# A change to a kernel

A Trainium2 kernel in raw Bass. Each change is traced through the code before it is run; then its result is given, and at the end why.

## The inputs

From the reference program:

~~~python
kernel_name = 'mk_xattn_ffn_d2_seqx_r4_788ec7'
~~~

The reference program's inputs, by name, type and shape:

~~~text
x: float32 [32, 128, 512]
ctx_2048: float32 [32, 128, 512]
L0_xattn_w: float32 [512]
L0_xattn_u: float32 [512]
L0_ffn_Wa: float32 [512, 1536]
L0_ffn_Wp: float32 [512, 512]
L0_ffn_w_std: float32 [16]
L0_ffn_w_rec: float32 [16]
L1_xattn_Wi: float32 [1536, 16]
L1_xattn_bi: float32 [16]
L1_xattn_Wf: float32 [1536, 16]
L1_xattn_bf: float32 [16]
L1_xattn_ln_scale: float32 [512]
L1_ffn_gate_w: float32 [512, 32]
L1_ffn_w_gate: float32 [32, 512, 192]
L1_ffn_w_up: float32 [32, 512, 192]
L1_ffn_w_down: float32 [32, 192, 512]
~~~

## The kernel

This version passes the check below. Parts that the changes do not touch are left out, as marked.

~~~python
from contextlib import ExitStack
import concourse.bass as bass
from concourse import mybir
F32 = mybir.dt.float32
BF16 = mybir.dt.bfloat16
F16 = mybir.dt.float16
U32 = mybir.dt.uint32
U16 = mybir.dt.uint16
ALU = mybir.AluOpType
ACT = mybir.ActivationFunctionType
AX = mybir.AxisListType
P = 128
# ... lines 13 to 16 left out
def build(nc, x, ctx_in, small, eye, fixed, fixed_half, gate_rows, Wa, Wp, ln_scale, gate_w, w_gate, w_up, w_down, out,
          NB=None, NE=None):
    B, T, D = x.shape
# ... lines 20 to 24 left out
    E = gate_w.shape[1]
    INTER = w_gate.shape[2]
    I2 = INTER - P
    CAP = 2 * (B * T * 8 // E)
    assert T == P and H == 16 and DH == 32 and KC == 4 and E == 32 and INTER == 192
    nb, ne = NB or B, NE or E
# ... lines 31 to 34 left out
    SLOTS = E * CAP
# ... lines 36 to 40 left out
    with ExitStack() as whole:
# ... lines 42 to 45 left out
        ps = whole.enter_context(nc.psum_tensor("ps", [P, 8, 512], F32))
        counts = sbw("counts", [P, E], U32)
# ... lines 48 to 72 left out
        with ExitStack() as ctx:
            def sb(name, shape, dt=F32):
                return ctx.enter_context(nc.sbuf_tensor(name, shape, dt))
            def once(name):
                return ctx.enter_context(nc.semaphore(name))
# ... lines 78 to 91 left out
            identb, ustrict = half_t[:, 0:P], half_t[:, P:2 * P]
            mask_ts = half_t[:, 2 * P:6 * P].rearrange("p (a t) -> p a t", a=4)
# ... lines 94 to 119 left out
            gw = sb("gw", [P, KC, E])
# ... lines 121 to 193 left out
            er = sb("er", [P, E])
            top = sb("top", [P, 8])
            er2 = sb("er2", [P, E])
            sel = sb("sel", [P, E])
            selb = sb("selb", [P, E], BF16)
            selacc = sb("selacc", [P, E], BF16)
            s8 = sb("s8", [P, 1])
            r8 = sb("r8", [P, 1])
            slot1 = sb("slot1", [P, E])
            trash = sb("trash", [P, 1])
            tok_f = sb("tok_f", [P, 1])
            kept = sb("kept", [P, E])
            key = sb("key", [P, E])
            key2 = sb("key2", [P, E])
            key3 = sb("key3", [P, E])
# ... lines 209 to 213 left out
            junk = sb("junk", [P, 8, E])
            pos = sb("pos", [P, E])
# ... lines 216 to 218 left out
            cntf = sb("cntf", [P, E])
# ... lines 220 to 223 left out
            dve_step = sem("dve_step")
# ... lines 225 to 264 left out
            k_copy_ready = once("k_copy_ready")
# ... lines 266 to 273 left out
            exps0_ready = once("exps0_ready")
# ... lines 275 to 286 left out
            q_ps = once("q_ps")
# ... lines 288 to 300 left out
            row_sums_ps = once("row_sums_ps")
# ... lines 302 to 313 left out
            exp_log_d2_ready_for_pe = once("exp_log_d2_ready_for_pe")
            exp_log_d0_ready = once("exp_log_d0_ready")
            rstd1_ready = once("rstd1_ready")
            project_ps = once("project_ps")
            xn_high_ready = once("xn_high_ready")
            head_squares_ready = once("head_squares_ready")
            sum_sizes_ready = once("sum_sizes_ready")
            router_ps = once("router_ps")
            vT_copy_ready = once("vT_copy_ready")
            weigh_cc_ready = once("weigh_cc_ready")
            weigh_gg_ready = once("weigh_gg_ready")
            router_exp_ready = once("router_exp_ready")
            router_exp_ready_for_dve = once("router_exp_ready_for_dve")
            head_rstd_ready = once("head_rstd_ready")
            scores_ps = once("scores_ps")
            wkv_inverse_ready = once("wkv_inverse_ready")
            places_ps = once("places_ps")
            forget_log_ready = once("forget_log_ready")
            second_residual_ready = once("second_residual_ready")
            y_turn_ps = once("y_turn_ps")
            make_keys_ready = once("make_keys_ready")
            rstd3_ready = once("rstd3_ready")
            weighted_v_ps = once("weighted_v_ps")
            row_sum_inverse_ready = once("row_sum_inverse_ready")
            pair_weights_ready = once("pair_weights_ready")
            exp_k_ready = once("exp_k_ready")
            past_weights_ready = once("past_weights_ready")
            head_norm_ready = once("head_norm_ready")
# ... lines 342 to 347 stand in the diff
            exps1_ready = once("exps1_ready")
            hold_ctx_ready = once("hold_ctx_ready")
            hold_ctx_ready_for_pool = once("hold_ctx_ready_for_pool")
            first_residual_ready = once("first_residual_ready")
            first_residual_ready_for_sp = once("first_residual_ready_for_sp")
            ctx_turn_ps = once("ctx_turn_ps")
            log_var1_ready = once("log_var1_ready")
            matched_weights_ready = once("matched_weights_ready")
            stabiliser_ready = once("stabiliser_ready")
            dve_step2 = once("dve_step2")
            KT_BANK = 1
            CT_BANK = 6
            YT_BANK = 1
            XN_BANK = 7
            Q_BANK = 7
            K_BANK = 2
            V_BANK = 5
            S_BANK = 0
            NM_BANK = 4
            SUM_BANK = 7
            O_BANK = 3
            PR_BANK = 5
            QT_BANK = 5
            G_BANK = 5
            WG_BANK = 6
            LD_BANK = 4
            QK_BANK = 0
            VC_BANK = 7
# ... lines 376 to 380 left out
            PL_BANK = 5
# ... lines 382 to 400 left out
            def scale(j, n, w_):
                return scl[:, j, n, :].unsqueeze(2).to_broadcast([P, H, w_])
# ... lines 403 to 474 left out
            def _(pool):
# ... lines 476 to 490 left out
                def clear_scratch():
# ... lines 492 to 495 left out
                    pool.iota(slot1[:, :], pattern=[[CAP // P, E]], base=1, channel_multiplier=0,
# ... lines 497 to 514 left out
                def make_pairs(earlier=None):
# ... lines 516 to 528 left out
                    done(pool.tensor_copy(pair[:, :, 0], tok_f[:, :].to_broadcast([P, 8])))
# ... lines 530 to 540 left out
                def make_keys():
# ... lines 542 to 545 left out
                    pool.tensor_scalar(kept[:, :], pos[:, :], float(CAP), None, ALU.is_lt)
                    pool.tensor_scalar(key3[:, :], pos[:, :], 0.5 - P / 2, 1.0 / P, ALU.add, ALU.mult)
                    done(pool.tensor_scalar(key2[:, :], pos[:, :], float(COLS), None, ALU.mult))
# ... lines 549 to 554 left out
                def spread_sums():
                    return pool.tensor_tensor(Rt[:, :, :], nx[:, :].unsqueeze(1).to_broadcast([P, 4, T]),
                                              hot[:, :].unsqueeze(2).to_broadcast([P, 4, T]), ALU.mult)
# ... lines 558 to 575 left out
                def step(j, on, at=None):
# ... lines 577 to 626 left out
                    if on(4):
                        pool.wait_ge(take_places_ready, 1)
                        pool.sem_inc(take_places_ready, -1)
# ... lines 630 to 663 left out
            def _(act):
# ... lines 665 to 738 left out
                def router_exp():
                    return act.activation(er[:, :], ps[:, R_BANK, 0:E], ACT.Exp, bias=nmx[:, :])
# ... lines 741 to 744 left out
                def q_copy():
                    return act.activation(flat(qs), ps[:, Q_BANK, :], ACT.Copy, scale=1.0 / WSC)
# ... lines 747 to 750 left out
                def k_copy():
                    return act.activation(flat(ks), ps[:, K_BANK, :], ACT.Copy, scale=1.0 / WSC)
# ... lines 753 to 773 left out
                def exps1():
                    return act.activation(flat(pT[:, 1, :, :]), ps[:, S_BANK + 1, :], ACT.Exp)
                def exps3():
                    return act.activation(flat(pT[:, 3, :, :]), ps[:, S_BANK + 3, :], ACT.Exp)
                def exps2():
                    return act.activation(flat(pT[:, 2, :, :]), ps[:, S_BANK + 2, :], ACT.Exp)
                def exps0():
                    return act.activation(flat(pT[:, 0, :, :]), ps[:, S_BANK + 0, :], ACT.Exp)
# ... lines 782 to 803 left out
                def step(j, on, at=None):
# ... lines 805 to 859 left out
                        max_copy()
                        sum_sizes().then_inc(sum_sizes_ready, 1)
                    if on(2):
                        act.wait_ge(act_step, 1)
                        act.sem_inc(act_step, -1)
                        rstd2()
                    if on(1):
                        act.wait_ge(hold_ctx_ready, 1)
                        act.sem_inc(hold_ctx_ready, -1)
                        act.sem_inc(hold_ctx_ready_for_pool, 1)
                    if on(0):
                        vT_copy().then_inc(vT_copy_ready, 1)
                    if at == 0:
                        split_rows(1, rows_scaled, rows_split)
                        split_rows(2, rows_scaled_pool, rows_split)
                        high_v_weights()
                    if at == 1:
                        high_p_weights()
                    if on(2):
                        minus_mean2().then_inc(act_step, 1)
                    if on(4):
                        act.wait_ge(router_max_ready, 1)
                        act.sem_inc(router_max_ready, -1)
                        router_exp().then_inc(router_exp_ready, 1)
                    if on(2):
                        act.wait_ge(act_step, 1)
                        act.sem_inc(act_step, -1)
                        norm_shift2().then_inc(act_step, 1)
# ... lines 888 to 897 stand in the diff
                        log_head_var().then_inc(act_step, 1)
# ... lines 899 to 904 stand in the diff
                        k_copy().then_inc(k_copy_ready, 1)
                    if on(2):
                        act.wait_ge(query_turn_ps, 1)
                        act.sem_inc(query_turn_ps, -1)
                        qT_copy().then_inc(qT_copy_ready, 1)
                    if on(0):
                        act.wait_ge(add_past_weights_ready, 1)
                        act.sem_inc(add_past_weights_ready, -1)
                        log_denominators().then_inc(act_step, 1)
                    if on(2):
                        act.wait_ge(gates_ps, 1)
                        act.sem_inc(gates_ps, -1)
                        gates_copy().then_inc(gates_copy_ready, 1)
                    if on(0):
                        act.wait_ge(act_step, 1)
                        act.sem_inc(act_step, -1)
                        wkv_inverse().then_inc(wkv_inverse_ready, 1)
                    if on(2):
                        act.wait_ge(centre_ps, 1)
                        act.sem_inc(centre_ps, -1)
                        centred_copy()
                        act.wait_ge(whole_gates_ps, 1)
                        act.sem_inc(whole_gates_ps, -1)
                        forget_size().then_inc(act_step, 1)
                        act.wait_ge(act_step, 1)
                        act.sem_inc(act_step, -1)
                        forget_exp().then_inc(act_step, 1)
                    if on(1):
# ... lines 933 to 939 left out
                    if on(1):
# ... lines 941 to 943 left out
                        exps1().then_inc(exps1_ready, 1)
                        exps3()
                        exps2()
                        exps0().then_inc(exps0_ready, 1)
# ... lines 948 to 963 left out
                    if on(1):
                        act.wait_ge(row_sums_ps, 1)
                        act.sem_inc(row_sums_ps, -1)
# ... lines 967 to 1003 left out
            def _(pe):
# ... lines 1005 to 1012 left out
                def head_product(j, bank):
                    def part(w_, k, c):
                        return w_[:, k, j, 4 * c:4 * c + 4, :].rearrange("p h d -> p (h d)")
                    for k in (0, 1, 3, 2):
                        for w_ in (wqkh, wqkl):
                            for c in range(4):
                                pe.matmul(ps[:, bank, c * T:(c + 1) * T], part(w_, k, c), xnh[:, k, :],
                                          start=(k == 0 and w_ is wqkh and c == 0), stop=False, skip_group_check=True)
                    for k in (0, 1, 3, 2):
                        for c in range(4):
                            m = pe.matmul(ps[:, bank, c * T:(c + 1) * T], part(wqkh, k, c), xnl[:, k, :],
                                          start=False, stop=True, skip_group_check=True)
                    return m
                def keep_busy(bank, n):
                    for _ in range(n):
                        pe.matmul(ps[:, bank, :], identb[:, :], mask_ts[:, :, :].rearrange("p a t -> p (a t)"),
                                  start=True, stop=True)
                def masks(bank, mask):
                    for q_ in range(4):
                        for r in range(4):
                            i = slice(32 * ((q_ + r) % 4), 32 * ((q_ + r) % 4) + 32)
                            pe.matmul(ps[32 * q_:32 * q_ + 32, bank + r, :], identb[i, i],
                                      mask[i, r, :].unsqueeze(1).to_broadcast([32, 4, T]),
                                      start=True, stop=False, skip_group_check=True)
# ... lines 1037 to 1043 left out
                        m = pe.matmul(ps[:, PR_BANK, :], ol[:, k, :], wph[:, k, :], start=False, stop=(k == KC - 1))
                    return m
                def ctx_turn():
                    return turn(CT_BANK, lambda c: ct[:, c * P:(c + 1) * P])
                def head_sums():
                    for c in range(4):
                        for r in range(4):
                            m = pe.matmul(ps[32 * r:32 * r + 32, HT_BANK, c * T:(c + 1) * T], vc[:, 4 * c + r, :],
                                          cm[:, r, c, :], start=True, stop=True)
                    return m
                def xn_turn():
                    return turn(XN_BANK, lambda c: xn[:, c * P:(c + 1) * P])
                def k_turn():
                    return turn(KT_BANK, lambda c: kn[:, c * P:(c + 1) * P])
                def max_back():
                    return pe.transpose(ps[:, EN_BANK, 0:P], efm[:, :], ident[:, :])
                def heads_back():
                    for c in range(4):
                        o = (c % 2) * 4 * (DH + 1)
                        m = pe.matmul(ps[:, HB_BANK + c // 2, o:o + 4 * (DH + 1)], hT[:, c, :],
                                      bmat[:, :, :].rearrange("p r e -> p (r e)"), start=True, stop=True)
                    return m
                def router():
                    for k in range(KC):
                        m = pe.matmul(ps[:, R_BANK, 0:E], zT[:, k, :], gw[:, k, :], start=(k == 0), stop=(k == KC - 1))
                    return m
                def q():
                    return head_product(0, Q_BANK)
                def k():
# ... lines 1073 to 1080 stand in the diff
                                          ks[32 * r:32 * r + 32, c, :], start=False, stop=True, skip_group_check=True)
                    return m
                def gates():
                    for j in range(2):
                        for k in range(KC):
                            m = pe.matmul(ps[32 * k:32 * k + 32, G_BANK, 0:T], wg[:, j, k, :], (qT, kT2)[j][:, k, :],
                                          start=(j == 0), stop=(j == 1))
                    return m
                def centre():
                    for c in range(4):
                        m = pe.matmul(ps[:, VC_BANK, c * P:(c + 1) * P], kT2[:, c, :], cmat[:, :], start=True, stop=True)
                    return m
                def places():
                    pe.matmul(ps[:, PL_BANK, 0:E], ustrict[:, :], selb[:, :], start=True, stop=False)
                    return pe.matmul(ps[:, PL_BANK, 0:E], onesb[:, :], selacc[:, :], start=False, stop=True)
                def whole_gates():
                    for n in range(2):
                        m = pe.matmul(ps[:, WG_BANK, n * T:(n + 1) * T], gsel[:, n, :], gates_part[:, :], start=True, stop=True)
                    return m
                def max_turn():
                    return pe.transpose(ps[:, NM_BANK, 0:T], nm[:, :], ident[:, :])
                def scores_turned():
                    masks(S_BANK, mask_st)
                    for c in range(4):
                        for r in range(4):
                            m = pe.matmul(ps[:, S_BANK + r, c * T:(c + 1) * T], ks[32 * r:32 * r + 32, c, :],
                                          qs[32 * r:32 * r + 32, c, :], start=False, stop=False, skip_group_check=True)
                    return m
                def minus_max():
                    for c in range(4):
                        for r in range(4):
                            m = pe.matmul(ps[:, S_BANK + r, c * T:(c + 1) * T], pick[32 * r:32 * r + 32, c, :],
                                          nmT[32 * r:32 * r + 32, :], start=False, stop=True, skip_group_check=True)
# ... lines 1114 to 1122 left out
                def row_sums():
                    for r in range(4):
                        m = pe.matmul(ps[32 * r:32 * r + 32, SUM_BANK, :], onesf[:, 0:DH],
                                      pT[:, r, :, :].rearrange("p c t -> p (c t)"), start=True, stop=True)
                    return m
# ... lines 1128 to 1134 left out
                def log_d():
                    masks(LD_BANK, mask_st)
                    for r in range(4):
                        m = pe.matmul(ps[:, LD_BANK + r, :], Lt[32 * r:32 * r + 32, :],
                                      Rt[32 * r:32 * r + 32, :, :].rearrange("p c t -> p (c t)"),
                                      start=False, stop=True, skip_group_check=True)
# ... lines 1141 to 1147 left out
                def step(j, on, at=None):
# ... lines 1149 to 1187 left out
                        xn_turn().then_inc(xn_turn_ps, 1)
                    if on(0):
                        pe.wait_ge(key_norm_ready, 1)
                        pe.sem_inc(key_norm_ready, -1)
                        k_turn().then_inc(k_turn_ps, 1)
                    if on(3):
                        pe.wait_ge(efm_part_ready, 1)
                        pe.sem_inc(efm_part_ready, -1)
                        max_back()
                        pe.wait_ge(hT_copy_ready, 1)
                        pe.sem_inc(hT_copy_ready, -1)
                        heads_back().then_inc(heads_back_ps, 1)
                    if on(4):
                        router().then_inc(router_ps, 1)
                    if at == 1:
                        pe.wait_ge(wts_scaled, 2)
                        pe.sem_inc(wts_scaled, -2)
                    if on(1):
                        pe.wait_ge(xn_low_ready, 1)
                        pe.sem_inc(xn_low_ready, -1)
                        q().then_inc(q_ps, 1)
                    if on(4):
                        pe.wait_ge(router_exp_ready, 1)
                        pe.sem_inc(router_exp_ready, -1)
                        pe.sem_inc(router_exp_ready_for_dve, 1)
                    if on(1):
                        k().then_inc(k_ps, 1)
                    if on(2):
# ... lines 1216 to 1229 stand in the diff
                        pe.sem_inc(qT_copy_ready, -1)
                        pe.wait_ge(spread_ctx_ready_for_pe, 1)
                        pe.sem_inc(spread_ctx_ready_for_pe, -1)
                        gates().then_inc(gates_ps, 1)
                        centre().then_inc(centre_ps, 1)
                    if on(4):
                        pe.wait_ge(choose_ready, 1)
                        pe.sem_inc(choose_ready, -1)
                    if on(2):
                        pe.wait_ge(gates_copy_ready, 1)
                        pe.sem_inc(gates_copy_ready, -1)
                    if on(4):
                        places().then_inc(places_ps, 1)
                    if on(2):
                        whole_gates().then_inc(whole_gates_ps, 1)
                    if on(1):
                        keep_busy(4, 2)
                        pe.wait_ge(row_max_ready, 1)
                        pe.sem_inc(row_max_ready, -1)
                        max_turn().then_inc(max_turn_ps, 1)
                        scores_turned()
                    if on(1):
                        pe.wait_ge(nmT_copy_ready, 1)
                        pe.sem_inc(nmT_copy_ready, -1)
                        minus_max().then_inc(minus_max_ps, 1)
                    if at == 1:
                        pe.wait_ge(v_weights_ready, 1)
                        pe.sem_inc(v_weights_ready, -1)
# ... lines 1258 to 1277 stand in the diff
                    if on(2):
                        pe.wait_ge(lt_part_ready, 1)
                        pe.sem_inc(lt_part_ready, -1)
                        pe.wait_ge(spread_sums_ready, 1)
                        pe.sem_inc(spread_sums_ready, -1)
                    if on(1):
                        pe.wait_ge(log_row_sums_ready_for_pe, 1)
                        pe.sem_inc(log_row_sums_ready_for_pe, -1)
                    if on(2):
                        log_d().then_inc(log_d_ps, 1)
                    if on(1):
                        pe.wait_ge(divide_by_row_sums_ready_for_pe, 1)
                        pe.sem_inc(divide_by_row_sums_ready_for_pe, -1)
                    if on(2):
                        qk().then_inc(qk_ps, 1)
                def active(j):
                    return lambda stage: 0 <= j - stage < nb
                step(0, active(0), at=0)
                step(1, active(1), at=1)
                step(2, active(2), at=2)
                step(3, active(3), at=3)
                step(4, active(4), at=4)
                step(5, active(5), at=5)
                with pe.Fori(6, nb) as j:
                    step(j, lambda stage: True)
                step(nb, active(nb), at=nb)
                step(nb + 1, active(nb + 1), at=nb + 1)
                step(nb + 2, active(nb + 2), at=nb + 2)
# ... lines 1306 to 1309 left out
                pe.matmul(ps[:, 7, 0:E], onesb[:, :], selacc[:, :], start=True, stop=True).then_inc(cnt_ps, 1)
            @block.vector
            def _(dve):
# ... lines 1313 to 1427 left out
                def router_max():
                    return dve.tensor_reduce(nmx[:, :], ps[:, R_BANK, 0:E], AX.X, ALU.max, negate=True)
                def normalizer_square():
                    return dve.scalar_tensor_tensor(nrm2[:, :], nrm[:, :], 1e-6, nrm[:, :], ALU.mult, ALU.mult)
                def own_ctx():
                    return dve.scalar_tensor_tensor(flat(cv), flat(cc), 1.0, flat(vT), ALU.mult, ALU.mult)
                def head_var():
                    return dve.scalar_tensor_tensor(hvar2[:, :], hvar[:, :], 1.0 / DH, nrm2[:, :], ALU.mult, ALU.add)
                def past_weights():
                    return dve.tensor_tensor_scan(flat(sq_), flat(dtab), flat(gg), 0.0, ALU.mult, ALU.add)
                def best_eight():
                    return dve.max(top[:, :], er[:, :])
                def weighted_ctx():
                    return dve.scalar_tensor_tensor(flat(gv), flat(gg), 1.0, flat(vT), ALU.mult, ALU.mult)
                def mark_best():
                    return dve.match_replace(er2[:, :], top[:, :], er[:, :], -1.0)
                def head_norm():
                    return dve.tensor_tensor(hn[:, :, :].rearrange("p (b h) d -> p b h d", b=2),
                                             ps[:, HB_BANK:HB_BANK + 2, 0:8 * (DH + 1)].rearrange("p b (h e) -> p b h e", e=DH + 1)[:, :, :, 0:DH],
                                             hrs[:, :].rearrange("p (b h) -> p b h", b=2).unsqueeze(3).to_broadcast([P, 2, 8, DH]), ALU.mult)
                def choose():
                    dve.tensor_scalar(sel[:, :], er2[:, :], 0.0, None, ALU.is_lt)
                    return dve.tensor_scalar(selb[:, :], er2[:, :], 0.0, None, ALU.is_lt)
                def past_ctx():
                    return dve.tensor_tensor_scan(flat(sp_), flat(dtab), flat(gv), 0.0, ALU.mult, ALU.add)
                def row_max():
                    return dve.tensor_reduce(nm[:, :].rearrange("p (r j) -> p r j", r=4)[:, :, 0:4],
                                             ps[:, S_BANK:S_BANK + 4, :].rearrange("p r (c t) -> p r c t", c=4), AX.X, ALU.max,
                                             negate=True)
                def denominator_error():
                    return dve.scalar_tensor_tensor(flat(gv), flat(cc), 1.0, flat(rden), ALU.mult, ALU.mult)
# ... lines 1459 to 1465 stand in the diff
                def newton_step():
                    return dve.scalar_tensor_tensor(flat(rden), flat(gv), 2.0, flat(rden), ALU.subtract, ALU.mult)
                def forget_sums():
                    return dve.tensor_tensor_scan(cum[:, :], onesf[:, :], lf[:, :], 0.0, ALU.mult, ALU.add)
                def stats3():
                    return dve.bn_stats(st[3][:, :], x3[:, :])
                def input_gates():
                    return dve.tensor_tensor(ai[:, :], ps[:, WG_BANK, 0:T], cum[:, :], ALU.subtract)
                def wkv_ratio():
                    return dve.scalar_tensor_tensor(flat(yy), flat(cv), -1.0, flat(rden), ALU.mult, ALU.mult)
                def running_max():
                    return dve.tensor_tensor_scan(cmx[:, :], onesf[:, :], ai[:, :], -3.0e38, ALU.mult, ALU.max)
                def moments3():
                    return dve.bn_aggr(mv[3][:, :], st[3][:, :])
                def minus_running_max():
                    return dve.tensor_scalar(nx[:, :], cmx[:, :], nmul[:, :], nadd[:, :], ALU.mult, ALU.add)
                def stabiliser():
                    return dve.scalar_tensor_tensor(fm[:, :], cum[:, :], 1.0, cmx[:, :], ALU.mult, ALU.add)
                def first_residual():
                    return dve.tensor_tensor(x1n[:, :], xt[:, :], ps[:, YT_BANK, :], ALU.add)
                def best_keys():
                    dve.tensor_reduce(s8[:, :], top[:, :], AX.X, ALU.add)
                    return dve.max(keys[:, :], key2[:, :])
                def stats1():
                    return dve.bn_stats(st[1][:, :], x1n[:, :])
                def third_norm():
                    return dve.tensor_scalar(zn[:, :], x3[:, :], mv[3][:, 0:1], rstd[3][:, 0:1], ALU.subtract, ALU.mult)
                def key_matches():
                    dve.reciprocal(r8[:, :], s8[:, :])
                    return dve.tensor_tensor(junk[:, :, :], key2[:, :].unsqueeze(1).to_broadcast([P, 8, E]),
                                             keys[:, :].unsqueeze(2).to_broadcast([P, 8, E]), ALU.is_equal)
                def divide_by_row_sums():
                    return dve.tensor_tensor(flat(oT), ps[:, O_BANK, :], rinv[:, :], ALU.mult)
                def matched_weights():
                    return dve.tensor_tensor(junk[:, :, :], junk[:, :, :], er[:, :].unsqueeze(1).to_broadcast([P, 8, E]), ALU.mult)
                def moments1():
                    return dve.bn_aggr(mv[1][:, :], st[1][:, :])
                def step(j, on, at=None):
# ... lines 1504 to 1564 left out
                        dve.wait_ge(head_squares_ready, 1)
                        dve.sem_inc(head_squares_ready, -1)
                        head_square_sums()
                        dve.wait_ge(sum_sizes_ready, 1)
                        dve.sem_inc(sum_sizes_ready, -1)
                        normalizer().then_inc(dve_step, 1)
                    if on(4):
                        dve.wait_ge(router_ps, 1)
                        dve.sem_inc(router_ps, -1)
                        router_max().then_inc(router_max_ready, 1)
                    if on(3):
                        dve.wait_ge(dve_step, 1)
                        dve.sem_inc(dve_step, -1)
                        normalizer_square().then_inc(dve_step, 1)
                    if on(0):
                        dve.wait_ge(vT_copy_ready, 1)
                        dve.sem_inc(vT_copy_ready, -1)
                        dve.wait_ge(weigh_cc_ready, 1)
                        dve.sem_inc(weigh_cc_ready, -1)
                        own_ctx()
                    if on(3):
                        dve.wait_ge(dve_step, 1)
                        dve.sem_inc(dve_step, -1)
                        head_var().then_inc(head_var_ready, 1)
                    if on(0):
                        dve.wait_ge(weigh_gg_ready, 1)
                        dve.sem_inc(weigh_gg_ready, -1)
                        past_weights().then_inc(past_weights_ready, 1)
                    if on(4):
# ... lines 1594 to 1609 stand in the diff
                        choose().then_inc(choose_ready, 1)
                    if on(0):
                        dve.wait_ge(dve_step, 1)
                        dve.sem_inc(dve_step, -1)
                        past_ctx().then_inc(dve_step, 1)
                    if on(1):
                        dve.wait_ge(scores_ps, 1)
                        dve.sem_inc(scores_ps, -1)
# ... lines 1618 to 1623 stand in the diff
                        dve.wait_ge(dve_step, 1)
                        dve.sem_inc(dve_step, -1)
                        denominator_error().then_inc(dve_step, 1)
# ... lines 1627 to 1636 stand in the diff
                        forget_gates().then_inc(dve_step, 1)
                    if on(0):
                        dve.wait_ge(dve_step, 1)
                        dve.sem_inc(dve_step, -1)
                        newton_step().then_inc(dve_step, 1)
                    if on(2):
                        dve.wait_ge(dve_step, 1)
                        dve.sem_inc(dve_step, -1)
                        forget_sums().then_inc(dve_step2, 1)
                    if on(3):
                        dve.wait_ge(second_residual_ready, 1)
                        dve.sem_inc(second_residual_ready, -1)
                        dve.sem_inc(x3_go, 1)
                        stats3().then_inc(dve_step, 1)
                    if on(2):
                        dve.wait_ge(dve_step2, 1)
                        dve.sem_inc(dve_step2, -1)
                        input_gates().then_inc(input_gates_ready, 1)
                    if on(0):
# ... lines 1656 to 1661 stand in the diff
                        dve.wait_ge(input_gates_ready, 1)
                        dve.sem_inc(input_gates_ready, -1)
                        dve.sem_inc(input_gates_ready_for_act, 1)
                        running_max().then_inc(dve_step, 1)
                    if on(3):
                        dve.wait_ge(dve_step, 1)
                        dve.sem_inc(dve_step, -1)
                        moments3().then_inc(moments3_ready, 1)
                    if on(2):
                        dve.wait_ge(dve_step, 1)
                        dve.sem_inc(dve_step, -1)
                        minus_running_max().then_inc(minus_running_max_ready, 1)
                        stabiliser().then_inc(stabiliser_ready, 1)
                    if on(0):
                        dve.wait_ge(y_turn_ps, 1)
                        dve.sem_inc(y_turn_ps, -1)
                        first_residual().then_inc(first_residual_ready, 1)
                    if on(4):
                        dve.wait_ge(make_keys_ready, 1)
                        dve.sem_inc(make_keys_ready, -1)
                        best_keys().then_inc(dve_step, 1)
                    if on(0):
                        dve.wait_ge(first_residual_ready, 1)
                        dve.sem_inc(first_residual_ready, -1)
                        dve.sem_inc(first_residual_ready_for_sp, 1)
                        stats1().then_inc(dve_step, 1)
                    if on(3):
                        dve.wait_ge(rstd3_ready, 1)
# ... lines 1690 to 1702 left out
                        dve.wait_ge(row_sum_inverse_ready, 1)
                        dve.sem_inc(row_sum_inverse_ready, -1)
                        divide_by_row_sums().then_inc(divide_by_row_sums_ready, 1)
                    if on(4):
                        dve.wait_ge(dve_step2, 1)
                        dve.sem_inc(dve_step2, -1)
                        matched_weights().then_inc(matched_weights_ready, 1)
                    if on(0):
                        dve.wait_ge(dve_step, 1)
                        dve.sem_inc(dve_step, -1)
                        moments1().then_inc(moments1_ready, 1)
                def active(j):
                    return lambda stage: 0 <= j - stage < nb
                step(0, active(0), at=0)
                dve.wait_ge(rows_split, 1)
                dve.sem_inc(rows_split, -1)
                low_rows(dve, 2).then_inc(wts_scaled, 1)
                dve.wait_ge(wg_loaded, 16 * 5)
                dve.sem_inc(wg_loaded, -16 * 5)
                done(dve.tensor_tensor(wg[:, 1, :, :], wg[:, 1, :, :], wg[:, 2, :, :], ALU.add))
                step(1, active(1), at=1)
                step(2, active(2), at=2)
                step(3, active(3), at=3)
                step(4, active(4), at=4)
                step(5, active(5), at=5)
                with dve.Fori(6, nb) as j:
                    step(j, lambda stage: True)
                step(nb, active(nb), at=nb)
                step(nb + 1, active(nb + 1), at=nb + 1)
                step(nb + 2, active(nb + 2), at=nb + 2)
                step(nb + 3, active(nb + 3), at=nb + 3)
                step(nb + 4, active(nb + 4), at=nb + 4)
                dve.sem_inc(last_chosen, 1)
                dve.wait_ge(cnt_ps, 1)
                dve.sem_inc(cnt_ps, -1)
                dve.tensor_scalar(cntf[:, :], ps[:, 7, 0:E], float(CAP), 1.0, ALU.min, ALU.max).then_inc(dve_step, 1)
                dve.wait_ge(dve_step, 1)
                dve.sem_inc(dve_step, -1)
                dve.tensor_copy(counts[:, :], cntf[:, :]).then_inc(dve_step, 1)
                dve.wait_ge(dve_step, 1)
                dve.sem_inc(dve_step, -1)
        with ExitStack() as ctx:
            def sb(name, shape, dt=F32):
                return ctx.enter_context(nc.sbuf_tensor(name, shape, dt))
            NGRP = CAP // GROUP
            USUAL = NGRP // 2 + 1
            wh = sb("wh", [P, 2, KC, 2 * INTER], F16)
            wl = sb("wl", [P, 2, KC, 2 * INTER], F16)
            xg = [sb(f"xg{b}", [P, 2, D]) for b in range(USUAL)]
            xh = sb("xh", [P, KC, GROUP], F16)
            xl = sb("xl", [P, KC, GROUP], F16)
            s1 = sb("s1", [P, GROUP])
            s2 = sb("s2", [I2, GROUP])
            h1 = sb("h1", [P, GROUP])
            h2 = sb("h2", [I2, GROUP])
            y = sb("y", [P, YBUF, 2, D])
            xs = sb("xs", [P, D])
            short_rows = sb("short_rows", [P, 1], U32)
            short_landed = sem("short_landed")
            short_free = sem("short_free")
            short_rows_ready = sem("short_rows_ready")
            w_staged = sem("w_staged")
            hi_ready = sem("hi_ready")
# ... lines 1766 to 1825 left out
            def _(pool):
# ... lines 1827 to 1849 left out
                def earlier_experts_added():
                    n_ = [pool.snap(n_added[k], min_val=16, max_val=16 * (E * NGRP + 2)) for k in range(YBUF)]
# ... lines 1852 to 1924 left out
            def _(pe):
# ... lines 1926 to 1930 left out
                def turn(b):
                    pe.reg_add(n_landed[b], n_landed[b], 32)
                    pe.wait_ge(landed[b], pe.snap(n_landed[b], min_val=32, max_val=32 * E * NGRP))
# ... lines 1934 to 1940 left out
                def turn_short():
                    pe.reg_add(n_short, n_short, 16)
                    pe.wait_ge(short_landed, pe.snap(n_short, min_val=16, max_val=16 * E))
# ... lines 1944 to 1948 left out
                def down(j, free=None):
                    pe.wait_ge(hx2_ready, 2)
                    pe.sem_inc(hx2_ready, -2)
                    for h in range(2):
                        o, t = ps[:, 5 + h, :], slice(h * P, h * P + P)
# ... lines 1954 to 1959 left out
                    for h in range(2):
                        o, t = ps[:, 5 + h, :], slice(h * P, h * P + P)
# ... lines 1962 to 1965 left out
                    for h in range(2):
                        o, t = ps[:, 5 + h, :], slice(h * P, h * P + P)
# ... lines 1968 to 2015 left out
            def _(act):
# ... lines 2017 to 2029 left out
                def all_scattered(k):
                    act.reg_add(n_added[k], n_added[k], 16)
                    n_ = act.snap(n_added[k], min_val=16, max_val=16 * (E * NGRP + 2))
# ... lines 2033 to 2219 left out
~~~

## The check

Each version is built for the chip and then run in the instruction-level simulator with its race detector on. The run must end, and the outputs must be finite and agree with the reference within bounds. A version can fail by a data race, a semaphore race, a deadlock, NaN or inf, wrong values, a read of memory that it has not written, or a refusal by the build. The simulator fills memory that was never written with NaN and refuses most reads of bytes that still belong to an earlier tile. The race detector takes semaphore waits and drains, with what follows from them, as order. Queue order serves between TensorE's matmuls and transposes, except in the row-tile case below; on another engine it does not order a compute instruction's write after an earlier compute instruction's read, whatever the distance. It also counts as data races, when nothing orders them, two engines on one PSUM bank and 32-partition quadrant, reads included; two matmuls from different row tiles of one tiling mode into one bank and quadrant; and two Pool instructions in which different Q7 cores both read or both write the same 16 partitions, the cores being counted from each operand's start partition. A wait on an engine's compute instruction covers its earlier compute instructions. Most reads of SBUF or PSUM bytes last written under another tensor's name are refused, padding included.

## Change 1, to the kernel above

~~~diff
--- before.py
+++ after.py
@@ -342,6 +342,8 @@
             head_norm_ready_for_pool = once("head_norm_ready_for_pool")
             take_places_ready = once("take_places_ready")
             places_taken = once("places_taken")
+            counted = once("counted")
+            q_copy_ready = once("q_copy_ready")
             minus_running_max_ready = once("minus_running_max_ready")
             log_row_sums_ready = once("log_row_sums_ready")
             log_row_sums_ready_for_pe = once("log_row_sums_ready_for_pe")
@@ -888,10 +890,6 @@
                         act.wait_ge(act_step, 1)
                         act.sem_inc(act_step, -1)
                         query_norm().then_inc(query_norm_ready, 1)
-                    if on(1):
-                        act.wait_ge(q_ps, 1)
-                        act.sem_inc(q_ps, -1)
-                        q_copy()
                     if on(3):
                         act.wait_ge(head_var_ready, 1)
                         act.sem_inc(head_var_ready, -1)
@@ -899,6 +897,10 @@
                         act.wait_ge(act_step, 1)
                         act.sem_inc(act_step, -1)
                         head_rstd().then_inc(head_rstd_ready, 1)
+                    if on(1):
+                        act.wait_ge(q_ps, 1)
+                        act.sem_inc(q_ps, -1)
+                        q_copy().then_inc(q_copy_ready, 1)
                     if on(1):
                         act.wait_ge(k_ps, 1)
                         act.sem_inc(k_ps, -1)
@@ -1073,8 +1075,14 @@
                     return head_product(1, K_BANK)
                 def query_turn():
                     return turn(QT_BANK, lambda c: qn[:, c * P:(c + 1) * P])
+                def score_masks(banks):
+                    for r in banks:
+                        for q_ in range(4):
+                            i = slice(32 * ((q_ + r) % 4), 32 * ((q_ + r) % 4) + 32)
+                            pe.matmul(ps[32 * q_:32 * q_ + 32, S_BANK + r, :], identb[i, i],
+                                      mask_ts[i, r, :].unsqueeze(1).to_broadcast([32, 4, T]),
+                                      start=True, stop=False, skip_group_check=True)
                 def scores():
-                    masks(S_BANK, mask_ts)
                     for c in range(4):
                         for r in range(4):
                             m = pe.matmul(ps[:, S_BANK + r, c * T:(c + 1) * T], qs[32 * r:32 * r + 32, c, :],
@@ -1216,14 +1224,17 @@
                         pe.wait_ge(query_norm_ready, 1)
                         pe.sem_inc(query_norm_ready, -1)
                         query_turn().then_inc(query_turn_ps, 1)
-                    if on(1):
-                        pe.wait_ge(k_copy_ready, 1)
-                        pe.sem_inc(k_copy_ready, -1)
                     if on(3):
                         pe.wait_ge(head_norm_ready, 1)
                         pe.sem_inc(head_norm_ready, -1)
                         pe.sem_inc(head_norm_ready_for_pool, 1)
                     if on(1):
+                        pe.wait_ge(q_copy_ready, 1)
+                        pe.sem_inc(q_copy_ready, -1)
+                        score_masks((0, 1, 3))
+                        pe.wait_ge(k_copy_ready, 1)
+                        pe.sem_inc(k_copy_ready, -1)
+                        score_masks((K_BANK - S_BANK,))
                         scores().then_inc(scores_ps, 1)
                     if on(2):
                         pe.wait_ge(qT_copy_ready, 1)
@@ -1258,20 +1269,20 @@
                     if on(4):
                         pe.wait_ge(places_taken, 1)
                         pe.sem_inc(places_taken, -1)
+                        pe.sem_inc(take_places_ready, 1)
                     if on(1):
                         v().then_inc(v_ps, 1)
+                    if on(1):
+                        pe.wait_ge(exps1_ready, 1)
+                        pe.sem_inc(exps1_ready, -1)
+                        pe.wait_ge(exps0_ready, 1)
+                        pe.sem_inc(exps0_ready, -1)
+                        row_sums().then_inc(row_sums_ps, 1)
                     if on(0):
                         pe.wait_ge(wkv_ratio_ready, 1)
                         pe.sem_inc(wkv_ratio_ready, -1)
-                    if on(1):
-                        pe.wait_ge(exps1_ready, 1)
-                        pe.sem_inc(exps1_ready, -1)
-                    if on(0):
                         y_turn().then_inc(y_turn_ps, 1)
                     if on(1):
-                        pe.wait_ge(exps0_ready, 1)
-                        pe.sem_inc(exps0_ready, -1)
-                        row_sums().then_inc(row_sums_ps, 1)
                         pe.wait_ge(v_copy_ready, 1)
                         pe.sem_inc(v_copy_ready, -1)
                         weighted_v().then_inc(weighted_v_ps, 1)
@@ -1459,7 +1470,8 @@
                 def add_past_ctx():
                     return dve.scalar_tensor_tensor(cv[:, :, 1:T], cv[:, :, 1:T], 1.0, sp_[:, :, 0:T - 1], ALU.mult, ALU.add)
                 def take_places():
-                    dve.tensor_copy(pos[:, :], ps[:, PL_BANK, 0:E]).then_inc(take_places_ready, 1)
+                    return dve.tensor_copy(pos[:, :], ps[:, PL_BANK, 0:E])
+                def count_chosen():
                     return dve.tensor_tensor(selacc[:, :], selacc[:, :], selb[:, :], ALU.add)
                 def forget_gates():
                     return dve.scalar_tensor_tensor(lf[:, :], ps[:, WG_BANK, T:2 * T], 0.0, fl[:, :], ALU.min, ALU.subtract)
@@ -1594,16 +1606,19 @@
                         dve.wait_ge(router_exp_ready_for_dve, 1)
                         dve.sem_inc(router_exp_ready_for_dve, -1)
                         best_eight().then_inc(dve_step, 1)
-                    if on(0):
-                        weighted_ctx().then_inc(dve_step, 1)
+                    if on(3):
+                        dve.wait_ge(head_rstd_ready, 1)
+                        dve.sem_inc(head_rstd_ready, -1)
+                        head_norm().then_inc(head_norm_ready, 1)
                     if on(4):
                         dve.wait_ge(dve_step, 1)
                         dve.sem_inc(dve_step, -1)
                         mark_best().then_inc(dve_step2, 1)
-                    if on(3):
-                        dve.wait_ge(head_rstd_ready, 1)
-                        dve.sem_inc(head_rstd_ready, -1)
-                        head_norm().then_inc(head_norm_ready, 1)
+                    if on(0):
+                        weighted_ctx().then_inc(dve_step, 1)
+                    if on(5):
+                        dve.wait_ge(counted, 1)
+                        dve.sem_inc(counted, -1)
                     if on(4):
                         dve.wait_ge(dve_step2, 1)
                         dve.sem_inc(dve_step2, -1)
@@ -1618,6 +1633,10 @@
                         row_max().then_inc(row_max_ready, 1)
                     if at == 1:
                         low_p_weights()
+                    if on(4):
+                        dve.wait_ge(places_ps, 1)
+                        dve.sem_inc(places_ps, -1)
+                        take_places().then_inc(places_taken, 1)
                     if on(0):
                         dve.wait_ge(wkv_inverse_ready, 1)
                         dve.sem_inc(wkv_inverse_ready, -1)
@@ -1627,10 +1646,6 @@
                         add_past_ctx()
                     if at == 0:
                         low_first_rows(0)
-                    if on(4):
-                        dve.wait_ge(places_ps, 1)
-                        dve.sem_inc(places_ps, -1)
-                        take_places().then_inc(places_taken, 1)
                     if on(2):
                         dve.wait_ge(forget_log_ready, 1)
                         dve.sem_inc(forget_log_ready, -1)
@@ -1656,6 +1671,8 @@
                         dve.wait_ge(dve_step, 1)
                         dve.sem_inc(dve_step, -1)
                         wkv_ratio().then_inc(wkv_ratio_ready, 1)
+                    if on(4):
+                        count_chosen().then_inc(counted, 1)
                     if at == 0:
                         low_first_rows(1)
                     if on(2):
~~~

### Trace

1. Inventory, in diff order.
   - Two semaphores, `counted` and `q_copy_ready`.
   - ACT: `q_copy` moves from before `log_head_var` to after `head_rstd`, and now increments.
   - PE: `score_masks(banks)` replaces `masks(S_BANK, mask_ts)` (banks 0-3).
   - PE: the `head_norm_ready` relay comes first. Then `q_copy_ready`, masks on 0, 1, 3, `k_copy_ready`, mask on 2, `scores`.
   - PE: after `places_taken` it increments `take_places_ready`. `row_sums` (bank 7) goes ahead of `y_turn` (bank 1).
   - DVE: `take_places` is split, `count_chosen` being the `selacc` add.
   - DVE: `head_norm` goes before `mark_best`, `weighted_ctx` after it. A wait on `counted` appears under `on(5)`.
   - DVE: `take_places` moves to just after `row_max`. `count_chosen` comes after `wkv_ratio`.

2. Does `q_copy` still read bank 7 before PE rewrites it? After `q()`, PE writes `k` (bank 2), `query_turn` (5), the masks and scores (0-3), `gates` (5), then `centre` (7). PE waits for `q_copy_ready` and `k_copy_ready` before `centre`. ACT waits for `q_ps` before the read. `head_rstd_ready` no longer covers `q_copy`, but its DVE consumer reads `HB_BANK` and `hrs`, neither of which `q_copy` writes. `qs` reaches `scores` through both waits.

3. Can masks on banks 0, 1, 3 meet a reader that `k_copy_ready` used to cover? On ACT the sequence is now `head_rstd`, `q_copy`, `k_copy`, adjacent. A wait on `q_copy` covers every earlier ACT compute instruction, so all that is lost is `k_copy` itself, which reads bank 2. Bank 2 is masked after `k_copy_ready`: `K_BANK - S_BANK` = 2. Bank 1 held `k_turn`; its ACT readers precede `q_copy`, and ordering through other engines is inherited as before, since `k_copy` itself waited only on PE's `k_ps`. The `head_norm_ready` wait still precedes the masks, so a `head_norm` read of these banks would be ordered.

4. Are the masks right, and legal by row tile? For r = 3, q_ = 0..3, the slices start at 96, 0, 32, 64; output quadrants are 0, 32, 64, 96. That is `masks` with the loops exchanged. Each bank and quadrant gets exactly one mask matmul, so two row tiles of this mode never share one. `scores` uses 32 rows by 128 columns, another tiling mode, on the TensorE queue. Each mask has `start=True` on its own quadrant, and all masks of a bank precede its scores. The Trainium skill's PSUM page says `first_mm` clears bank × quadrants, so no mask clears another's bits.

5. `dve_step` around the reordering, all stages active: `best_eight` raises it to 1, `head_norm` does not touch it, the wait takes it to 0, `mark_best` raises `dve_step2`, `weighted_ctx` raises `dve_step` to 1. `choose` consumes `dve_step2`, and `past_ctx` consumes `weighted_ctx`'s increment. With `on(4)` false, `weighted_ctx` alone feeds `past_ctx`; with `on(0)` false, `best_eight` alone feeds `mark_best`. No wait has two candidates here.
   The pair `denominator_error` and `forget_gates` also lands on `dve_step`. Both are DVE increments in one queue, which the skill calls strict FIFO, so the first to arrive is `denominator_error`'s, as `newton_step` needs.

6. Does moving `weighted_ctx` later expose `gv`, `gg` or `vT`? `gv` was last read by `newton_step`, whose completion fed `wkv_ratio`'s wait. `past_weights_ready` was already raised before `weighted_ctx`, so consumers of that signal had no order on it before either. The next-trip overwriter of `gg` must already be ordered after the later `denominator_error`, which reads `cc`; that of `vT` is likely ordered too. `choose_ready` still follows `weighted_ctx`.

7. `counted`: `count_chosen` runs at step j for stage 4, the wait at step j+1 for stage 5.
   - First: increment at step 4 (batch 0), wait at step 5 (5-5 = 0).
   - Middle: inside `Fori` both are on; the step starts at 1, falls to 0, ends at 1.
   - Last: increment at nb+3, wait at nb+4, where stage 5 gives nb-1 and stage 4 gives nb, inactive. DVE calls `step(nb + 4, ...)`. It ends at 0, and `last_chosen` is raised after that wait, so the final matmul sees the full `selacc`.

8. Is `selacc` complete for the next `places`? The next trip waits for `counted`, runs `choose`, raises `choose_ready`; PE waits for that before `places`. The write after read holds: DVE waits for `places_ps` before `take_places`, ahead of `count_chosen`. `selb` is read by `count_chosen`, ordered after `choose` through `choose_ready` and `places_ps`. The next `choose` cannot overwrite it before `counted`.

9. Does bank 5 stay clean? PE waits for `gates_copy_ready` before `places`, DVE for `places_ps` before the read, PE for `places_taken` before `v()` rewrites it. `take_places` reads PSUM on DVE, which is legal.

10. `take_places_ready` now comes from PE, after it waits for the completed `tensor_copy` into `pos`. Can the next increment meet an unconsumed value? Pool decrements, makes keys, raises `make_keys_ready`; DVE waits on it, later runs the next `choose`, and PE needs `choose_ready`. That closes the semaphore order and the rewrite of `pos`. Pool loses cover over DVE's `denominator_error` and `add_past_ctx`. In steps 0-3 Pool never had that cover, as stage 4 is off, so rewriting `cc` cannot rest on it.

11. Deadlock from the earlier `take_places`? PE reaches `places` after `choose_ready` and `gates_copy_ready`. ACT's `gates_copy` precedes `wkv_inverse`, which DVE waited for at this point anyway. The wait needs nothing DVE does later. PE's relay follows `row_max_ready` and `nmT_copy_ready`, both independent of Pool's key work.

12. `row_sums` first: could `exps0` depend on `y_turn`? ACT issues exps1, 3, 2, 0 consecutively without a wait, and `y_turn` already required `exps1_ready`. So nothing new blocks. Bank 7's last reader, `centred_copy`, precedes the exps on ACT. `y_turn` on bank 1 still follows `exps1`; `weighted_v` on bank 3 follows `exps0`, which covers `exps3`.

13. `q_copy_ready`: one increment and one decrement per stage 1; the next increment needs a later `q_ps` from PE after its decrement. The total of semaphores is not visible; growth is two.

14. Weighing: every suspicion closed. The riskiest new access is `count_chosen`'s late write to `selacc`, closed by `dve.wait_ge(counted, 1)` ahead of `choose`. Residual risk is in left-out Pool and ACT lines that leaned on dropped cover. The forecast is a pass.

Verdict before the run: it passes the check (chance of passing: 86 in 100).

### Result

The version passed the check. It also gave the right result on a Trainium2 chip.

## Why change 1 passed

A near version failed with a data race:

~~~text
PsumBankConflict: PSUM bank conflict (core 0): Activation READ(ps) and the earlier PE WRITE(ps) both use PSUM bank 2, partitions 0-31, and nothing orders them: the earlier instruction is PE instruction #123 and engine Activation is only synchronized with PE instructions through #120.
Prior Instruction I-2028 :  PE Matmult out=[dt.float32@ps_set+1024:[[4096, 32], [1, 512]]] in=[dt.bfloat16@half_t_set+82432:[[1280, 32], [0, 4], [1, 128]], dt.bfloat16@half_t_set+81984:[[1280, 32], [1, 32]]] start_tensor_calc=True stop_tensor_calc=False tile_size=(32, 32) tile_position=(64, 0) 
[cut]
~~~

From that version to this one:

~~~diff
--- before.py
+++ after.py
@@ -1076,6 +1076,11 @@
                 def query_turn():
                     return turn(QT_BANK, lambda c: qn[:, c * P:(c + 1) * P])
-                def score_masks():
-                    masks(S_BANK, mask_ts)
+                def score_masks(banks):
+                    for r in banks:
+                        for q_ in range(4):
+                            i = slice(32 * ((q_ + r) % 4), 32 * ((q_ + r) % 4) + 32)
+                            pe.matmul(ps[32 * q_:32 * q_ + 32, S_BANK + r, :], identb[i, i],
+                                      mask_ts[i, r, :].unsqueeze(1).to_broadcast([32, 4, T]),
+                                      start=True, stop=False, skip_group_check=True)
                 def scores():
                     for c in range(4):
@@ -1227,7 +1232,8 @@
                         pe.wait_ge(q_copy_ready, 1)
                         pe.sem_inc(q_copy_ready, -1)
-                        score_masks()
+                        score_masks((0, 1, 3))
                         pe.wait_ge(k_copy_ready, 1)
                         pe.sem_inc(k_copy_ready, -1)
+                        score_masks((K_BANK - S_BANK,))
                         scores().then_inc(scores_ps, 1)
                     if on(2):
@@ -1744,6 +1750,4 @@
                 step(nb + 3, active(nb + 3), at=nb + 3)
                 step(nb + 4, active(nb + 4), at=nb + 4)
-                dve.wait_ge(counted, 1)
-                dve.sem_inc(counted, -1)
                 dve.sem_inc(last_chosen, 1)
                 dve.wait_ge(cnt_ps, 1)
~~~

The riskiest place is PSUM bank 2, where `K_BANK = 2` and `S_BANK + 2` coincide. PE now starts the score masks once `q_copy_ready` is met, while ACT issues `k_copy` only after `q_copy`. That `k_copy` reads `ps[:, K_BANK, :]`.

The line that keeps this right is `pe.wait_ge(k_copy_ready, 1)` ahead of `score_masks((K_BANK - S_BANK,))`. Only banks 0, 1 and 3 are masked before it. In the kernel before the change, the same wait stood ahead of `masks(S_BANK, mask_ts)` inside `scores()`.

The near version called `score_masks()` for all four banks before that wait. Its message names a PE write with `tile_size=(32, 32) tile_position=(64, 0)` at `ps_set+1024`. That is 2 × 512 elements, hence bank 2. For r = 2 and q_ = 0 the slice starts at 32 × 2 = 64 and the output is partitions 0-31, so the write is a bank 2 mask. The ACT read is likely `k_copy`, which the message does not name. ACT was synchronized with PE only through #120 and the mask is #123.

The rule comes from the check and the message: two engines on one bank and quadrant need an order. The Trainium skill's PSUM page says such a collision raises an error on the chip.

The trace in hindsight. The forecast was right. Step 3 decided it: it found that moving the masks loses only the cover over `k_copy`, and closed that with the `k_copy_ready` wait and `K_BANK - S_BANK` = 2. Step 6 (overwriters of the inputs of `weighted_ctx`) and step 10 (Pool's lost cover over `denominator_error` and `add_past_ctx`) rested partly on left-out Pool lines. Step 3 also inherited the order of bank 1's readers through other engines, step 12 did not see the lines just ahead of `exps1`, and step 13 could not form the semaphore total. The passing run settles these doubts for the check, and the chip run gave the right result.

To carry over. When a wait is split so that PE can write some PSUM banks earlier, list for each bank the last read on the other engine, and keep any bank whose reader the earlier wait does not cover behind the original wait.
